# Splitting the Vector engine's second-layer term sums into four parts per tile and re-spacing the first-layer cross matmuls and their evacuation

A Trainium2 kernel in raw Bass, reviewed for correctness before it was run.

## The reference

~~~python
import numpy as np
import jax
import jax.numpy as jnp
def _softmax(x, axis=-1):
    return jax.nn.softmax(x, axis=axis)
def _gelu(x):
    return jax.nn.gelu(x, approximate=True)
def _silu(x):
    return jax.nn.silu(x)
def _sigmoid(x):
    return jax.nn.sigmoid(x)
def _layernorm(x, axis=-1, eps=1e-05):
    m = jnp.mean(x, axis=axis, keepdims=True)
    v = jnp.var(x, axis=axis, keepdims=True)
    return (x - m) / jnp.sqrt(v + eps)
def _scatter_add(tgt, idx, src, axis=0):
    return tgt.at[idx].add(src)
def _segment_sum(src, seg, n):
    return jax.ops.segment_sum(src, seg, n)
kernel_name = 'mk_dlrm_tower_d1_rec_r8_e83bab'
def setup_inputs(seed: int=0):
    np.random.seed(seed)
    _w = jnp.asarray
    def _rec_inputs():
        import jax
        import jax.numpy as jnp
        _tk = jax.random.key(seed)
        dense_ctx = jax.random.normal(jax.random.fold_in(_tk, 190), (512, 16), jnp.float32)
        ids = jnp.stack([jax.random.randint(jax.random.fold_in(_tk, 200 + f), (512,), 0, v, jnp.int32) for f, v in enumerate([1250, 125000, 1000, 1000, 1000, 125000, 1250, 12500, 125000, 1250, 1250, 1000, 1000, 1000, 1000, 12500, 1250, 125000, 12500, 12500, 12500, 12500, 1000, 125000, 125000, 12500, 12500, 1000, 1250, 1250, 12500, 1250, 1000, 1250, 1000, 125000, 1000, 125000, 1000])], axis=1)
        tbl_0 = 0.05 * jax.random.normal(jax.random.fold_in(_tk, 500 + 0), (1250, 16), jnp.float32)
        tbl_1 = 0.05 * jax.random.normal(jax.random.fold_in(_tk, 500 + 1), (125000, 16), jnp.float32)
        tbl_2 = 0.05 * jax.random.normal(jax.random.fold_in(_tk, 500 + 2), (1000, 16), jnp.float32)
        tbl_3 = 0.05 * jax.random.normal(jax.random.fold_in(_tk, 500 + 3), (1000, 16), jnp.float32)
        tbl_4 = 0.05 * jax.random.normal(jax.random.fold_in(_tk, 500 + 4), (1000, 16), jnp.float32)
        tbl_5 = 0.05 * jax.random.normal(jax.random.fold_in(_tk, 500 + 5), (125000, 16), jnp.float32)
        tbl_6 = 0.05 * jax.random.normal(jax.random.fold_in(_tk, 500 + 6), (1250, 16), jnp.float32)
        tbl_7 = 0.05 * jax.random.normal(jax.random.fold_in(_tk, 500 + 7), (12500, 16), jnp.float32)
        tbl_8 = 0.05 * jax.random.normal(jax.random.fold_in(_tk, 500 + 8), (125000, 16), jnp.float32)
        tbl_9 = 0.05 * jax.random.normal(jax.random.fold_in(_tk, 500 + 9), (1250, 16), jnp.float32)
        tbl_10 = 0.05 * jax.random.normal(jax.random.fold_in(_tk, 500 + 10), (1250, 16), jnp.float32)
        tbl_11 = 0.05 * jax.random.normal(jax.random.fold_in(_tk, 500 + 11), (1000, 16), jnp.float32)
        tbl_12 = 0.05 * jax.random.normal(jax.random.fold_in(_tk, 500 + 12), (1000, 16), jnp.float32)
        tbl_13 = 0.05 * jax.random.normal(jax.random.fold_in(_tk, 500 + 13), (1000, 16), jnp.float32)
        tbl_14 = 0.05 * jax.random.normal(jax.random.fold_in(_tk, 500 + 14), (1000, 16), jnp.float32)
        tbl_15 = 0.05 * jax.random.normal(jax.random.fold_in(_tk, 500 + 15), (12500, 16), jnp.float32)
        tbl_16 = 0.05 * jax.random.normal(jax.random.fold_in(_tk, 500 + 16), (1250, 16), jnp.float32)
        tbl_17 = 0.05 * jax.random.normal(jax.random.fold_in(_tk, 500 + 17), (125000, 16), jnp.float32)
        tbl_18 = 0.05 * jax.random.normal(jax.random.fold_in(_tk, 500 + 18), (12500, 16), jnp.float32)
        tbl_19 = 0.05 * jax.random.normal(jax.random.fold_in(_tk, 500 + 19), (12500, 16), jnp.float32)
        tbl_20 = 0.05 * jax.random.normal(jax.random.fold_in(_tk, 500 + 20), (12500, 16), jnp.float32)
        tbl_21 = 0.05 * jax.random.normal(jax.random.fold_in(_tk, 500 + 21), (12500, 16), jnp.float32)
        tbl_22 = 0.05 * jax.random.normal(jax.random.fold_in(_tk, 500 + 22), (1000, 16), jnp.float32)
        tbl_23 = 0.05 * jax.random.normal(jax.random.fold_in(_tk, 500 + 23), (125000, 16), jnp.float32)
        tbl_24 = 0.05 * jax.random.normal(jax.random.fold_in(_tk, 500 + 24), (125000, 16), jnp.float32)
        tbl_25 = 0.05 * jax.random.normal(jax.random.fold_in(_tk, 500 + 25), (12500, 16), jnp.float32)
        tbl_26 = 0.05 * jax.random.normal(jax.random.fold_in(_tk, 500 + 26), (12500, 16), jnp.float32)
        tbl_27 = 0.05 * jax.random.normal(jax.random.fold_in(_tk, 500 + 27), (1000, 16), jnp.float32)
        tbl_28 = 0.05 * jax.random.normal(jax.random.fold_in(_tk, 500 + 28), (1250, 16), jnp.float32)
        tbl_29 = 0.05 * jax.random.normal(jax.random.fold_in(_tk, 500 + 29), (1250, 16), jnp.float32)
        tbl_30 = 0.05 * jax.random.normal(jax.random.fold_in(_tk, 500 + 30), (12500, 16), jnp.float32)
        tbl_31 = 0.05 * jax.random.normal(jax.random.fold_in(_tk, 500 + 31), (1250, 16), jnp.float32)
        tbl_32 = 0.05 * jax.random.normal(jax.random.fold_in(_tk, 500 + 32), (1000, 16), jnp.float32)
        tbl_33 = 0.05 * jax.random.normal(jax.random.fold_in(_tk, 500 + 33), (1250, 16), jnp.float32)
        tbl_34 = 0.05 * jax.random.normal(jax.random.fold_in(_tk, 500 + 34), (1000, 16), jnp.float32)
        tbl_35 = 0.05 * jax.random.normal(jax.random.fold_in(_tk, 500 + 35), (125000, 16), jnp.float32)
        tbl_36 = 0.05 * jax.random.normal(jax.random.fold_in(_tk, 500 + 36), (1000, 16), jnp.float32)
        tbl_37 = 0.05 * jax.random.normal(jax.random.fold_in(_tk, 500 + 37), (125000, 16), jnp.float32)
        tbl_38 = 0.05 * jax.random.normal(jax.random.fold_in(_tk, 500 + 38), (1000, 16), jnp.float32)
        _rk = jax.random.fold_in(_tk, 7)
        W_top1 = 0.05 * jax.random.normal(jax.random.fold_in(_tk, 801), (400, 512), jnp.float32)
        W_top2 = 0.0441942 * jax.random.normal(jax.random.fold_in(_tk, 802), (512, 256), jnp.float32)
        W_top3 = 0.0625 * jax.random.normal(jax.random.fold_in(_tk, 803), (256, 1), jnp.float32)
        b_top1 = jnp.zeros((512,), jnp.float32)
        b_top2 = jnp.zeros((256,), jnp.float32)
        return (dense_ctx, ids, tbl_0, tbl_1, tbl_2, tbl_3, tbl_4, tbl_5, tbl_6, tbl_7, tbl_8, tbl_9, tbl_10, tbl_11, tbl_12, tbl_13, tbl_14, tbl_15, tbl_16, tbl_17, tbl_18, tbl_19, tbl_20, tbl_21, tbl_22, tbl_23, tbl_24, tbl_25, tbl_26, tbl_27, tbl_28, tbl_29, tbl_30, tbl_31, tbl_32, tbl_33, tbl_34, tbl_35, tbl_36, tbl_37, tbl_38, W_top1, b_top1, W_top2, b_top2, W_top3)
    dense_ctx, ids, tbl_0, tbl_1, tbl_2, tbl_3, tbl_4, tbl_5, tbl_6, tbl_7, tbl_8, tbl_9, tbl_10, tbl_11, tbl_12, tbl_13, tbl_14, tbl_15, tbl_16, tbl_17, tbl_18, tbl_19, tbl_20, tbl_21, tbl_22, tbl_23, tbl_24, tbl_25, tbl_26, tbl_27, tbl_28, tbl_29, tbl_30, tbl_31, tbl_32, tbl_33, tbl_34, tbl_35, tbl_36, tbl_37, tbl_38, W_top1, b_top1, W_top2, b_top2, W_top3 = _rec_inputs()
    def _L0_rec_setup():
        import jax, jax.numpy as jnp
        import numpy as np
        B, F0, D = (256, 39, 16)
        CROSS = [128, 128, 128]
        key = jax.random.key(seed)
        k0, k1, k2, k3 = jax.random.split(key, 4)
        inputs = jax.random.normal(k0, (B, F0, D), dtype=jnp.float32)
        f0 = jax.random.normal(k1, (F0 * F0, CROSS[0]), dtype=jnp.float32) * 0.05
        f1 = jax.random.normal(k2, (CROSS[0] * F0, CROSS[1]), dtype=jnp.float32) * 0.05
        f2 = jax.random.normal(k3, (CROSS[1] * F0, CROSS[2]), dtype=jnp.float32) * 0.05
        return {'inputs': inputs, 'f0': f0, 'f1': f1, 'f2': f2}
    _L0_rec_all = _L0_rec_setup()
    _L0_rec_in = {k: v for k, v in _L0_rec_all.items() if k in ('f0', 'f1', 'f2')}
    del _L0_rec_all
    return {'dense_ctx': dense_ctx, 'ids': ids, 'tbl_0': tbl_0, 'tbl_1': tbl_1, 'tbl_2': tbl_2, 'tbl_3': tbl_3, 'tbl_4': tbl_4, 'tbl_5': tbl_5, 'tbl_6': tbl_6, 'tbl_7': tbl_7, 'tbl_8': tbl_8, 'tbl_9': tbl_9, 'tbl_10': tbl_10, 'tbl_11': tbl_11, 'tbl_12': tbl_12, 'tbl_13': tbl_13, 'tbl_14': tbl_14, 'tbl_15': tbl_15, 'tbl_16': tbl_16, 'tbl_17': tbl_17, 'tbl_18': tbl_18, 'tbl_19': tbl_19, 'tbl_20': tbl_20, 'tbl_21': tbl_21, 'tbl_22': tbl_22, 'tbl_23': tbl_23, 'tbl_24': tbl_24, 'tbl_25': tbl_25, 'tbl_26': tbl_26, 'tbl_27': tbl_27, 'tbl_28': tbl_28, 'tbl_29': tbl_29, 'tbl_30': tbl_30, 'tbl_31': tbl_31, 'tbl_32': tbl_32, 'tbl_33': tbl_33, 'tbl_34': tbl_34, 'tbl_35': tbl_35, 'tbl_36': tbl_36, 'tbl_37': tbl_37, 'tbl_38': tbl_38, 'W_top1': W_top1, 'b_top1': b_top1, 'W_top2': W_top2, 'b_top2': b_top2, 'W_top3': W_top3, 'L0_rec_f0': _L0_rec_in['f0'], 'L0_rec_f1': _L0_rec_in['f1'], 'L0_rec_f2': _L0_rec_in['f2']}
def reference(dense_ctx, ids, tbl_0, tbl_1, tbl_2, tbl_3, tbl_4, tbl_5, tbl_6, tbl_7, tbl_8, tbl_9, tbl_10, tbl_11, tbl_12, tbl_13, tbl_14, tbl_15, tbl_16, tbl_17, tbl_18, tbl_19, tbl_20, tbl_21, tbl_22, tbl_23, tbl_24, tbl_25, tbl_26, tbl_27, tbl_28, tbl_29, tbl_30, tbl_31, tbl_32, tbl_33, tbl_34, tbl_35, tbl_36, tbl_37, tbl_38, W_top1, b_top1, W_top2, b_top2, W_top3, L0_rec_f0, L0_rec_f1, L0_rec_f2):
    import jax
    import jax.numpy as jnp
    def _L0_rec_ref(inputs, f0, f1, f2):
        import jax, jax.numpy as jnp
        import numpy as np
        B, F0, D = (256, 39, 16)
        CROSS = [128, 128, 128]
        filters = [f0, f1, f2]
        x0 = inputs
        xk = inputs
        outs = []
        for W in filters:
            b, f, d = x0.shape
            g = xk.shape[1]
            z = jnp.einsum('bfd,bgd->bfgd', x0, xk).reshape(b, f * g, d)
            cur = jnp.einsum('bpd,pm->bmd', z, W)
            outs.append(cur)
            xk = cur
        result = jnp.concatenate(outs, axis=1)
        return jnp.sum(result, axis=-1)
    e = jnp.stack([tbl_0[ids[:, 0]], tbl_1[ids[:, 1]], tbl_2[ids[:, 2]], tbl_3[ids[:, 3]], tbl_4[ids[:, 4]], tbl_5[ids[:, 5]], tbl_6[ids[:, 6]], tbl_7[ids[:, 7]], tbl_8[ids[:, 8]], tbl_9[ids[:, 9]], tbl_10[ids[:, 10]], tbl_11[ids[:, 11]], tbl_12[ids[:, 12]], tbl_13[ids[:, 13]], tbl_14[ids[:, 14]], tbl_15[ids[:, 15]], tbl_16[ids[:, 16]], tbl_17[ids[:, 17]], tbl_18[ids[:, 18]], tbl_19[ids[:, 19]], tbl_20[ids[:, 20]], tbl_21[ids[:, 21]], tbl_22[ids[:, 22]], tbl_23[ids[:, 23]], tbl_24[ids[:, 24]], tbl_25[ids[:, 25]], tbl_26[ids[:, 26]], tbl_27[ids[:, 27]], tbl_28[ids[:, 28]], tbl_29[ids[:, 29]], tbl_30[ids[:, 30]], tbl_31[ids[:, 31]], tbl_32[ids[:, 32]], tbl_33[ids[:, 33]], tbl_34[ids[:, 34]], tbl_35[ids[:, 35]], tbl_36[ids[:, 36]], tbl_37[ids[:, 37]], tbl_38[ids[:, 38]]], axis=1)
    z = _L0_rec_ref(e, L0_rec_f0, L0_rec_f1, L0_rec_f2)
    z = z.reshape(z.shape[0], -1)
    h = jnp.concatenate([z, dense_ctx], axis=1)
    h = jnp.maximum(h @ W_top1 + b_top1, 0.0)
    h = jnp.maximum(h @ W_top2 + b_top2, 0.0)
    y = h @ W_top3
    return y
_drawn_inputs = setup_inputs
def setup_inputs(seed=0):
    import zlib
    import numpy as np
    out = dict(_drawn_inputs(seed))
    spreads = {'b_top1': (0.0, 0.605), 'b_top2': (0.0, 0.28)}
    factors = {'tbl_0': 4.428,
     'tbl_1': 4.865,
     'tbl_2': 4.733,
     'tbl_3': 5.015,
     'tbl_4': 4.989,
     'tbl_5': 5.146,
     'tbl_6': 4.784,
     'tbl_7': 4.786,
     'tbl_8': 4.974,
     'tbl_9': 4.626,
     'tbl_10': 4.823,
     'tbl_11': 4.825,
     'tbl_12': 4.523,
     'tbl_13': 4.582,
     'tbl_14': 4.878,
     'tbl_15': 5.108,
     'tbl_16': 5.24,
     'tbl_17': 4.919,
     'tbl_18': 5.054,
     'tbl_19': 5.012,
     'tbl_20': 4.972,
     'tbl_21': 4.787,
     'tbl_22': 4.655,
     'tbl_23': 4.843,
     'tbl_24': 4.781,
     'tbl_25': 4.454,
     'tbl_26': 4.966,
     'tbl_27': 5.365,
     'tbl_28': 4.726,
     'tbl_29': 4.628,
     'tbl_30': 4.945,
     'tbl_31': 4.504,
     'tbl_32': 5.038,
     'tbl_33': 4.982,
     'tbl_34': 4.643,
     'tbl_35': 4.893,
     'tbl_36': 4.787,
     'tbl_37': 5.076,
     'tbl_38': 5.125,
     'L0_rec_f1': 4.87,
     'L0_rec_f2': 8.0}
    for name, (base, spread) in spreads.items():
        noise = np.random.default_rng([zlib.crc32(name.encode()), seed]).standard_normal(out[name].shape)
        drawn = base * np.exp(spread * noise) if base else spread * noise
        out[name] = jnp.asarray(drawn.astype(out[name].dtype))
    for name, factor in factors.items():
        out[name] = (out[name] * factor).astype(out[name].dtype)
    return out
~~~

## The kernel before

This version passed the check below.

~~~python
from contextlib import ExitStack
import numpy as np
import concourse.bass as bass
from concourse import mybir
from concourse.alu_op_type import AluOpType as ALU
F32 = mybir.dt.float32
F32R = mybir.dt.float32r
I32 = mybir.dt.int32
ACT = mybir.ActivationFunctionType
AX_X = mybir.AxisListType.X
FIELDS = 39
EMB = 16
BATCH = 512
MAPS = 128
P = 128
SAMPLES = P // EMB
TILES = 4
CHUNKS = 4
GROUPS = BATCH // P
GROUP_TILES = TILES * CHUNKS
CHUNK = TILES * P
CHUNK_SAMPLES = TILES * SAMPLES
SHIFTS = (FIELDS + 1) // 2
SHIFT0 = FIELDS - SHIFTS + 1
PAIRS = SHIFTS * FIELDS
CROSS = PAIRS - FIELDS
BLOCK_SHIFTS = P // FIELDS
BLOCK = BLOCK_SHIFTS * FIELDS
PAIR_BLOCKS = -(-SHIFTS // BLOCK_SHIFTS)
def block_shifts(k):
    return range(BLOCK_SHIFTS * k, min(BLOCK_SHIFTS * (k + 1), SHIFTS))
def block_rows(k):
    return len(block_shifts(k)) * FIELDS
BANK_FIELDS = 4
BANKS = -(-FIELDS // BANK_FIELDS)
RING = 5
ACT_BANKS = (0, 2, 3, 5, 6, 8, 9)
DVE_BANKS = (1, 4, 7)
assert sorted(ACT_BANKS + DVE_BANKS) == list(range(BANKS))
def bank_fields(j):
    return range(BANK_FIELDS * j, min(BANK_FIELDS * (j + 1), FIELDS))
ACT_SLOT = {f: n for n, f in enumerate(f for j in ACT_BANKS for f in bank_fields(j))}
DVE_ORDER = [f for j in DVE_BANKS for f in bank_fields(j)]
SLOTS = len(ACT_SLOT) + 2
POS_CROSS1 = (0, 5, 10, 15, 20, 25, 30)
POS_CROSS1_LATE = (8, 12, 16, 20, 23, 27, 30)
POS_C1_HIGH = 32
POS_C1_LOW = 33
POS_TILE_T = 5
POS_ROWS = 28
POS_FIELD_T = (29, 32, 35, 38)
POS_POOLED = 2
POS_CROSS3 = (176, 177, 178, 179, 180, 181)
POS_OUT2 = 180
POS_OUT3 = 182
POS_TOWER1 = (184, 185, 186, 187)
POS_RELU1 = 188
POS_TOWER2 = 190
POS_RELU2 = 191
POS_TOWER3 = 194
POS_Y = 195
FIRST = 4
GATHER_STEPS = 7
MLP1 = 512
MLP2 = 256
DENSE = 16
K_MLP1 = 3
def at(group, per_group, const):
    return group * per_group + const
def cin_program(nc, ids, tables, dense_t, w0_a, w0_b, w1, w2, wt1, bt1, wt2, bt2, wt3, out):
    with ExitStack() as ctx:
        def sb(name, shape, dt=F32):
            return ctx.enter_context(nc.sbuf_tensor(name, shape, dt))
        def sem(name):
            return ctx.enter_context(nc.semaphore(name))
        prod = ctx.enter_context(nc.psum_tensor("prod", [P, RING, 512], F32))
        aux = ctx.enter_context(nc.psum_tensor("aux", [P, 512], F32))
        mid = ctx.enter_context(nc.psum_tensor("mid", [P, 512], F32))
        pool_ps = ctx.enter_context(nc.psum_tensor("pool_ps", [P, 512], F32))
        ids_sb = sb("ids_sb", [P, FIELDS], I32)
        rows = sb("rows", [P, 2 * FIELDS, EMB])
        x_field = sb("x_field", [2 * FIELDS, P * EMB])
        x_col = sb("x_col", [P, CHUNKS, TILES, FIELDS])
        pair_one = sb("pair_one", [BLOCK, 2, CHUNK])
        pairs = sb("pairs", [BLOCK, 2, PAIR_BLOCKS, CHUNK])
        w0_sum = sb("w0_sum", [BLOCK, PAIR_BLOCKS, MAPS])
        w1_h = sb("w1_h", [P, FIELDS * MAPS], F32R)
        w1_l = sb("w1_l", [P, FIELDS * MAPS], F32R)
        w2_sb = sb("w2_sb", [P, FIELDS * MAPS])
        c1_h = sb("c1_h", [P, 2, CHUNK], F32R)
        c1_l = sb("c1_l", [P, 2, CHUNK], F32R)
        terms = sb("terms", [P, 2, SLOTS, MAPS])
        c2 = sb("c2", [P, 2, MAPS])
        x_diag = sb("x_diag", [P, TILES, SAMPLES, FIELDS + 1])
        pooled = sb("pooled", [P, FIELDS + 1, P])
        out1 = sb("out1", [P, P])
        out1_done = sb("out1_done", [P, P])
        out2 = sb("out2", [P, P])
        out3 = sb("out3", [P, P])
        dense_sb = sb("dense_sb", [DENSE, BATCH])
        wt1_sb = sb("wt1_sb", [P, K_MLP1, MLP1])
        wt1_d = sb("wt1_d", [DENSE, MLP1])
        wt2_sb = sb("wt2_sb", [P, MLP1 // P, MLP2])
        wt3_sb = sb("wt3_sb", [P, MLP2 // P])
        bt1_sb = sb("bt1_sb", [P, MLP1 // P])
        bt2_sb = sb("bt2_sb", [P, MLP2 // P])
        h1 = sb("h1", [P, MLP1 // P, P])
        h2 = sb("h2", [P, MLP2 // P, P])
        y_sb = sb("y_sb", [1, BATCH])
        ident = sb("ident", [P, P])
        own = sb("own", [P, SAMPLES])
        warm = sb("warm", [P, 1])
        w1_raw = pooled[:, :, :].rearrange("p f b -> p (f b)")[:, 0:FIELDS * MAPS]
        w0_a_raw = terms[:, 0, 0:PAIR_BLOCKS, :]
        w0_b_raw = terms[:, 0, PAIR_BLOCKS:2 * PAIR_BLOCKS, :]
        ids_loaded = sem("ids_loaded")
        w0_loaded = sem("w0_loaded")
        w1_loaded = sem("w1_loaded")
        w2_loaded = sem("w2_loaded")
        tower_loaded = sem("tower_loaded")
        rows_loaded = sem("rows_loaded")
        rows_doubled = sem("rows_doubled")
        consts_step = sem("consts_step")
        consts_ready = sem("consts_ready")
        w0_zeroed = sem("w0_zeroed")
        w0_ready = sem("w0_ready")
        w1_high = sem("w1_high")
        w1_ready = sem("w1_ready")
        field_t_ready = sem("field_t_ready")
        field_t_copied = sem("field_t_copied")
        tile_t_ready = sem("tile_t_ready")
        x_col_ready = sem("x_col_ready")
        one_loaded = [sem(f"one_loaded_{n}") for n in range(2)]
        other_loaded = [[sem(f"other_loaded_{n}_{k}") for k in range(PAIR_BLOCKS)] for n in range(2)]
        first_pairs_ready = sem("first_pairs_ready")
        pairs_ready = sem("pairs_ready")
        cross1_ready = sem("cross1_ready")
        c1_high = sem("c1_high")
        c1_low = sem("c1_low")
        out1_saved = sem("out1_saved")
        out1_ready = sem("out1_ready")
        prod_ready = sem("prod_ready")
        act_bank_done = sem("act_bank_done")
        dve_unit_done = sem("dve_unit_done")
        c2_ready = sem("c2_ready")
        x_diag_ready = sem("x_diag_ready")
        pool_ready = sem("pool_ready")
        pooled_saved = sem("pooled_saved")
        cross3_ready = sem("cross3_ready")
        out2_ready = sem("out2_ready")
        out3_ready = sem("out3_ready")
        h1_ready = sem("h1_ready")
        h1_saved = sem("h1_saved")
        h2_ready = sem("h2_ready")
        h2_saved = sem("h2_saved")
        y_ready = sem("y_ready")
        y_saved = sem("y_saved")
        y_stored = sem("y_stored")
        def act_count(group, t, n):
            return at(group, len(ACT_BANKS) * GROUP_TILES, len(ACT_BANKS) * t + n)
        def dve_count(group, t, n):
            return at(group, len(DVE_ORDER) * GROUP_TILES, len(DVE_ORDER) * t + n)
        def tile_count(group, t, per_tile=1):
            return at(group, per_tile * GROUP_TILES, per_tile * t)
        def chunk_count(group, c, per_chunk=1):
            return at(group, per_chunk * CHUNKS, per_chunk * c)
        def parity_count(group, c, per_chunk):
            return at(group, per_chunk * CHUNKS // 2, per_chunk * (c // 2 + 1))
        def is_first(group, c):
            return isinstance(group, int) and group == 0 and c == 0
        def wait_pairs(eng, group, c, k):
            if is_first(group, c):
                eng.wait_ge(first_pairs_ready, k + 1)
            else:
                eng.wait_ge(pairs_ready, chunk_count(group, c, PAIR_BLOCKS) + (k + 1 - PAIR_BLOCKS))
        def make_pairs(ns, c, k, done):
            n = block_rows(k)
            ns.tensor_tensor(pairs[0:n, c % 2, k, :], pairs[0:n, c % 2, k, :], pair_one[0:n, c % 2, :],
                             ALU.mult).then_inc(done, 1)
        def comes_late(group, c):
            return c % CHUNKS == 0 or isinstance(group, int) and group == 0 and c == 1
        def pool_products(group, c, i):
            todo = [(c + 1, k) for k in ((1,), (2, 3), (4, 5, 6), ())[i]]
            if i == 0 and comes_late(group, c + 1):
                todo = [(c + 1, 0)] + todo
            if i == TILES - 1 and not comes_late(group, c + 2):
                todo = todo + [(c + 2, 0)]
            return [(chunk, k) for chunk, k in todo if not (is_last(group) and chunk >= CHUNKS)]
        def run(step, eng, before):
            before()
            for t in range(FIRST):
                step(0, t)
            with eng.Fori(0, GROUPS - 1) as group:
                for t in range(FIRST, FIRST + GROUP_TILES):
                    step(group, t)
            for t in range(FIRST, GROUP_TILES):
                step(GROUPS - 1, t)
        def is_last(group):
            return isinstance(group, int) and group == GROUPS - 1
        def is_start(group, t):
            return isinstance(group, int) and group == 0 and t == 0
        block = ctx.enter_context(nc.Block())
        @block.sync
        def _(sp):
            sp.dma_start(ids_sb[:, :], ids[0:P, :]).then_inc(ids_loaded, 16)
            full, rest = (PAIR_BLOCKS - 1) * BLOCK, block_rows(PAIR_BLOCKS - 1)
            sp.dma_start(w0_a_raw[0:BLOCK, 0:PAIR_BLOCKS - 1, :],
                         w0_a[0:full, :].rearrange("(k p) m -> p k m", p=BLOCK)).then_inc(w0_loaded, 16)
            sp.dma_start(w0_a_raw[0:rest, PAIR_BLOCKS - 1, :], w0_a[full:PAIRS, :]).then_inc(w0_loaded, 16)
            sp.dma_start(w0_b_raw[0:BLOCK, 0:PAIR_BLOCKS - 1, :],
                         w0_b[0:full, :].rearrange("(k p) m -> p k m", p=BLOCK)).then_inc(w0_loaded, 16)
            sp.wait_ge(w0_zeroed, 1)
            sp.dma_start(w0_b_raw[0:CROSS - full, PAIR_BLOCKS - 1, :], w0_b[full:CROSS, :]).then_inc(w0_loaded, 16)
            sp.dma_start(w1_raw.rearrange("g (f m) -> g f m", m=MAPS),
                         w1.rearrange("(f g) m -> g f m", g=MAPS)).then_inc(w1_loaded, 16)
            sp.dma_start(w2_sb[:, :].rearrange("g (f m) -> g f m", m=MAPS),
                         w2.rearrange("(f g) m -> g f m", g=MAPS)).then_inc(w2_loaded, 16)
            sp.dma_start(wt1_sb[:, :, :], wt1[0:K_MLP1 * P, :].rearrange("(k p) m -> p k m", p=P)).then_inc(tower_loaded, 16)
            sp.dma_start(wt1_d[:, :], wt1[K_MLP1 * P:, :]).then_inc(tower_loaded, 16)
            sp.dma_start(wt2_sb[:, :, :], wt2.rearrange("(k p) m -> p k m", p=P)).then_inc(tower_loaded, 16)
            sp.dma_start(wt3_sb[:, :], wt3).then_inc(tower_loaded, 16)
            sp.dma_start(bt1_sb[:, :], bt1).then_inc(tower_loaded, 16)
            sp.dma_start(bt2_sb[:, :], bt2).then_inc(tower_loaded, 16)
            sp.dma_start(dense_sb[:, :], dense_t).then_inc(tower_loaded, 16)
            def spread_fields(group, c):
                cols = slice((c % CHUNKS) * CHUNK, (c % CHUNKS + 1) * CHUNK)
                if c % CHUNKS == 0:
                    sp.wait_ge(field_t_copied, at(group, len(POS_FIELD_T), (c // CHUNKS + 1) * len(POS_FIELD_T)))
                elif not (isinstance(group, int) and group == 0 and c < 2):
                    sp.wait_ge(cross1_ready, chunk_count(group, c - 1))
                for r in range(BLOCK_SHIFTS):
                    sp.dma_start(pair_one[r * FIELDS:(r + 1) * FIELDS, c % 2, :],
                                 x_field[0:FIELDS, cols]).then_inc(one_loaded[c % 2], 16)
                for k in range(PAIR_BLOCKS):
                    for r, t in enumerate(block_shifts(k)):
                        sp.dma_start(pairs[r * FIELDS:(r + 1) * FIELDS, c % 2, k, :],
                                     x_field[SHIFT0 + t:SHIFT0 + t + FIELDS, cols]).then_inc(other_loaded[c % 2][k], 16)
            spread_fields(0, 0)
            spread_fields(0, 1)
            with sp.Fori(0, GROUPS - 1) as group:
                sp.wait_ge(rows_loaded, at(group, 16 * FIELDS, 16 * FIELDS))
                sp.dma_start(ids_sb[:, :], ids[bass.ds(group * P + P, P), :]).then_inc(ids_loaded, 16)
                for c in range(2, 2 + CHUNKS):
                    spread_fields(group, c)
            for c in range(2, CHUNKS):
                spread_fields(GROUPS - 1, c)
            sp.wait_ge(y_saved, GROUPS)
            sp.dma_start(out, y_sb[:, :]).then_inc(y_stored, 16)
            sp.wait_ge(y_stored, 16)
        @block.gpsimd
        def _(pool):
            def gather(fields):
                for f in fields:
                    nc.gpsimd.indirect_dma_start(
                        rows[:, f, :], None, tables[f],
                        bass.IndirectOffsetOnAxis(ap=ids_sb[:, f:f + 1], axis=0)).then_inc(rows_loaded, 16)
            def products(group, c, k):
                if k == 0:
                    pool.wait_ge(one_loaded[c % 2], parity_count(group, c, 16 * BLOCK_SHIFTS))
                pool.wait_ge(other_loaded[c % 2][k], parity_count(group, c, 16 * len(block_shifts(k))))
                make_pairs(nc.gpsimd, c, k, pairs_ready)
            def before():
                nc.gpsimd.memset(ident[:, :], 0.0).then_inc(consts_step, 1)
                nc.gpsimd.memset(own[:, :], 1.0).then_inc(consts_step, 1)
                pool.wait_ge(consts_step, 2)
                nc.gpsimd.affine_select(out=ident[:, :], in_=ident[:, :], compare_op=ALU.not_equal, fill=1.0,
                                        base=0, pattern=[[-1, P]], channel_multiplier=1)
                nc.gpsimd.affine_select(out=own[:, :], in_=own[:, :], compare_op=ALU.is_ge, fill=0.0,
                                        base=0, pattern=[[-EMB, SAMPLES]], channel_multiplier=1).then_inc(consts_step, 1)
                pool.wait_ge(consts_step, 3)
                nc.gpsimd.affine_select(out=own[:, :], in_=own[:, :], compare_op=ALU.is_ge, fill=0.0,
                                        base=EMB - 1, pattern=[[EMB, SAMPLES]], channel_multiplier=-1).then_inc(consts_step, 1)
                pool.wait_ge(consts_step, 4)
                nc.gpsimd.tensor_copy(x_diag[:, :, :, FIELDS],
                                      own[:, :].unsqueeze(1).broadcast_to([P, TILES, SAMPLES])).then_inc(consts_ready, 1)
                pool.wait_ge(ids_loaded, 16)
                gather(range(FIELDS))
            per_step = -(-FIELDS // GATHER_STEPS)
            def step(group, t):
                c, i = t // TILES, t % TILES
                gathers = FIRST <= t < FIRST + GATHER_STEPS and not is_last(group)
                if gathers and t == FIRST:
                    pool.wait_ge(ids_loaded, at(group, 16, 32))
                    pool.wait_ge(field_t_ready, at(group, len(POS_FIELD_T), len(POS_FIELD_T)))
                pool.wait_ge(x_col_ready, chunk_count(group, c + 1))
                if not (isinstance(group, int) and group == 0 and t < TILES):
                    pool.wait_ge(pool_ready, tile_count(group, t - TILES + 1))
                nc.gpsimd.tensor_tensor(
                    x_diag[:, i, :, 0:FIELDS],
                    x_col[:, c % CHUNKS, i, 0:FIELDS].unsqueeze(1).broadcast_to([P, SAMPLES, FIELDS]),
                    own[:, :].unsqueeze(2).broadcast_to([P, SAMPLES, FIELDS]), ALU.mult).then_inc(x_diag_ready, 1)
                for chunk, k in pool_products(group, c, i):
                    products(group, chunk, k)
                if gathers:
                    gather(range(FIELDS)[(t - FIRST) * per_step:(t - FIRST + 1) * per_step])
            run(step, pool, before)
        @block.tensor
        def _(pe):
            def field_transposes(group, g, bank):
                pe.wait_ge(consts_ready, 1)
                if g == 0:
                    pe.wait_ge(rows_doubled, at(group, 1, 1))
                    if not (isinstance(group, int) and group == 0):
                        pe.wait_ge(x_col_ready, chunk_count(group, 0))
                elif bank is aux:
                    pe.wait_ge(field_t_copied, at(group, len(POS_FIELD_T), g))
                for d in range(4):
                    mm = pe.matmul(bank[0:2 * FIELDS, d * P:(d + 1) * P], rows[:, :, 4 * g + d], ident[:, :],
                                   start=True, stop=True)
                mm.then_inc(field_t_ready, 1)
            def tile_transposes(group, c):
                pe.wait_ge(consts_ready, 1)
                if c % CHUNKS == 0:
                    pe.wait_ge(field_t_copied, at(group, len(POS_FIELD_T), (c // CHUNKS + 1) * len(POS_FIELD_T)))
                if not is_first(group, c):
                    pe.wait_ge(x_col_ready, chunk_count(group, c))
                for i in range(TILES):
                    cols = (c % CHUNKS * TILES + i) * P
                    mm = pe.matmul(aux[:, i * FIELDS:(i + 1) * FIELDS], x_field[0:FIELDS, cols:cols + P],
                                   ident[0:FIELDS, 0:FIELDS], start=True, stop=True)
                mm.then_inc(tile_t_ready, 1)
            def cross1(group, c, k):
                if k == 0:
                    if is_first(group, c):
                        pe.wait_ge(w0_ready, 1)
                    else:
                        pe.wait_ge(out1_saved, chunk_count(group, c))
                wait_pairs(pe, group, c, k)
                n = block_rows(k)
                mm = pe.matmul(mid[:, :], w0_sum[0:n, k, :], pairs[0:n, c % 2, k, :],
                               start=(k == 0), stop=(k == PAIR_BLOCKS - 1))
                if k == PAIR_BLOCKS - 1:
                    mm.then_inc(cross1_ready, 1)
            def pool_columns(group, t):
                pe.wait_ge(c2_ready, tile_count(group, t + 1, 2))
                pe.wait_ge(x_diag_ready, tile_count(group, t + 1))
                if not is_start(group, t):
                    pe.wait_ge(pooled_saved, tile_count(group, t))
                n = SAMPLES * (FIELDS + 1)
                pe.matmul(pool_ps[:, 0:n], c2[:, t % 2, :],
                          x_diag[:, t % TILES, :, :].rearrange("p b f -> p (b f)"),
                          start=True, stop=True).then_inc(pool_ready, 1)
            def cross3(group, fields):
                if fields[0] == 0:
                    pe.wait_ge(pooled_saved, tile_count(group, GROUP_TILES))
                    pe.wait_ge(w2_loaded, 16)
                for f in fields:
                    mm = pe.matmul(aux[:, 0:P], w2_sb[:, f * MAPS:(f + 1) * MAPS], pooled[:, f, :],
                                   start=(f == 0), stop=(f == FIELDS - 1))
                if fields[-1] == FIELDS - 1:
                    mm.then_inc(cross3_ready, 1)
            def tower1(group, j):
                if j == 0:
                    pe.wait_ge(out3_ready, at(group, 1, 1))
                    pe.wait_ge(out1_ready, at(group, 1, 1))
                    pe.wait_ge(out2_ready, at(group, 1, 1))
                    pe.wait_ge(tower_loaded, 16 * 7)
                cols = slice(j * P, (j + 1) * P)
                for k, z in enumerate((out1_done[:, :], out2[:, :], out3[:, :])):
                    pe.matmul(aux[:, cols], wt1_sb[:, k, cols], z, start=(k == 0), stop=False)
                mm = pe.matmul(aux[:, cols], wt1_d[:, cols], dense_sb[:, bass.ds(group * P, P)],
                               start=False, stop=True)
                if j == MLP1 // P - 1:
                    mm.then_inc(h1_ready, 1)
            def tower2(group):
                pe.wait_ge(h1_saved, at(group, 1, 1))
                for j in range(MLP2 // P):
                    cols = slice(j * P, (j + 1) * P)
                    for k in range(MLP1 // P):
                        mm = pe.matmul(aux[:, cols], wt2_sb[:, k, cols], h1[:, k, :],
                                       start=(k == 0), stop=(k == MLP1 // P - 1))
                mm.then_inc(h2_ready, 1)
            def tower3(group):
                pe.wait_ge(h2_saved, at(group, 1, 1))
                for k in range(MLP2 // P):
                    mm = pe.matmul(aux[0:1, 0:P], wt3_sb[:, k:k + 1], h2[:, k, :],
                                   start=(k == 0), stop=(k == MLP2 // P - 1))
                mm.then_inc(y_ready, 1)
            def before():
                for g in range(4):
                    field_transposes(0, g, prod[:, g, :])
                tile_transposes(0, 0)
                for k in range(PAIR_BLOCKS):
                    cross1(0, 0, k)
            cross3_step = -(-FIELDS // len(POS_CROSS3))
            def step(group, t):
                c, i = t // TILES, t % TILES
                for j in range(BANKS):
                    n = BANKS * t + j
                    if i == 0 and j == 0:
                        pe.wait_ge(c1_low, chunk_count(group, c + 1))
                        if is_start(group, t):
                            pe.wait_ge(w1_ready, 1)
                    if not (isinstance(group, int) and group == 0 and n < RING):
                        tb, jb = (n - RING) // BANKS, (n - RING) % BANKS
                        if jb in ACT_BANKS:
                            pe.wait_ge(act_bank_done, act_count(group, tb, ACT_BANKS.index(jb) + 1))
                        else:
                            pe.wait_ge(dve_unit_done, dve_count(group, tb, BANK_FIELDS * (DVE_BANKS.index(jb) + 1)))
                    fs = bank_fields(j)
                    cols = slice(fs[0] * MAPS, (fs[-1] + 1) * MAPS)
                    bank = prod[:, n % RING, 0:len(fs) * MAPS]
                    high = c1_h[:, c % 2, i * P:(i + 1) * P]
                    low = c1_l[:, c % 2, i * P:(i + 1) * P]
                    pe.matmul(bank, high, w1_h[:, cols], start=True, stop=False)
                    pe.matmul(bank, high, w1_l[:, cols], start=False, stop=False)
                    pe.matmul(bank, low, w1_h[:, cols], start=False, stop=True).then_inc(prod_ready, 1)
                    pos = BANKS * i + j
                    next_chunk = not (is_last(group) and c + 1 >= CHUNKS)
                    if next_chunk:
                        positions = POS_CROSS1_LATE if comes_late(group, c + 1) else POS_CROSS1
                        if pos in positions:
                            cross1(group, c + 1, positions.index(pos))
                        if pos == POS_TILE_T:
                            tile_transposes(group, c + 1)
                    if c % CHUNKS == 2 and pos in POS_FIELD_T and not is_last(group):
                        field_transposes(group + 1, POS_FIELD_T.index(pos), aux)
                    if j == POS_POOLED and not (isinstance(group, int) and group == 0 and t < 2):
                        pool_columns(group, t - 2)
                    if n in POS_CROSS3:
                        first = POS_CROSS3.index(n) * cross3_step
                        cross3(group, range(FIELDS)[first:first + cross3_step])
                    if n in POS_TOWER1:
                        tower1(group, POS_TOWER1.index(n))
                    if n == POS_TOWER2:
                        tower2(group)
                    if n == POS_TOWER3:
                        tower3(group)
            run(step, pe, before)
            last = GROUPS - 1
            pool_columns(last, GROUP_TILES - 2)
            pool_columns(last, GROUP_TILES - 1)
            cross3(last, range(FIELDS))
            for j in range(MLP1 // P):
                tower1(last, j)
            tower2(last)
            tower3(last)
        @block.scalar
        def _(act):
            def copy_fields(group, g, bank):
                if g == 0 and not (isinstance(group, int) and group == 0):
                    act.wait_ge(pairs_ready, chunk_count(group, 0, PAIR_BLOCKS) - PAIR_BLOCKS)
                act.wait_ge(field_t_ready, at(group, 4, g + 1))
                nc.scalar.activation(
                    x_field[:, :].rearrange("f (b d) -> f d b", d=EMB)[:, 4 * g:4 * g + 4, :],
                    bank[0:2 * FIELDS, :].rearrange("f (d b) -> f d b", b=P), ACT.Copy).then_inc(field_t_copied, 1)
            def copy_columns(group, c):
                act.wait_ge(tile_t_ready, chunk_count(group, c + 1))
                nc.scalar.activation(x_col[:, c % CHUNKS, :, :],
                                     aux[:, 0:TILES * FIELDS].rearrange("p (i f) -> p i f", f=FIELDS),
                                     ACT.Copy).then_inc(x_col_ready, 1)
            def c1_highs(group, c):
                act.wait_ge(cross1_ready, chunk_count(group, c + 1))
                nc.scalar.activation(c1_h[:, c % 2, :], mid[:, :], ACT.Copy).then_inc(c1_high, 1)
            def save_pooled(group, t):
                act.wait_ge(pool_ready, tile_count(group, t + 1))
                if t == GROUP_TILES:
                    act.wait_ge(out2_ready, at(group, 1, 1))
                b = SAMPLES * (t % GROUP_TILES)
                nc.scalar.activation(
                    pooled[:, :, b:b + SAMPLES],
                    pool_ps[:, 0:SAMPLES * (FIELDS + 1)].rearrange("g (b f) -> g f b", b=SAMPLES),
                    ACT.Copy).then_inc(pooled_saved, 1)
            def save_out2(group):
                act.wait_ge(pooled_saved, tile_count(group, GROUP_TILES))
                nc.scalar.activation(out2[:, :], pooled[:, FIELDS, :], ACT.Copy).then_inc(out2_ready, 1)
            def before():
                act.wait_ge(consts_ready, 1)
                nc.scalar.activation(warm[:, :], ident[:, 0:1], ACT.Copy)
                for g in range(4):
                    copy_fields(0, g, prod[:, g, :])
                copy_columns(0, 0)
                c1_highs(0, 0)
                act.wait_ge(w0_ready, 1)
            def step(group, t):
                c, i = t // TILES, t % TILES
                for j in range(BANKS):
                    if j in ACT_BANKS:
                        if i == 0 and j == 0:
                            act.wait_ge(x_col_ready, chunk_count(group, c + 1))
                        if j == 0 and not (isinstance(group, int) and group == 0 and t < 2):
                            act.wait_ge(c2_ready, tile_count(group, t - 1, 2))
                        act.wait_ge(prod_ready, tile_count(group, t, BANKS) + (j + 1))
                        for f in bank_fields(j):
                            b = f % BANK_FIELDS
                            a = nc.scalar.activation(
                                terms[:, t % 2, ACT_SLOT[f], :],
                                prod[:, (BANKS * t + j) % RING, b * MAPS:(b + 1) * MAPS], ACT.Copy,
                                scale=x_col[:, c % CHUNKS, i, f:f + 1])
                        a.then_inc(act_bank_done, 1)
                    pos = BANKS * i + j
                    if not (is_last(group) and c + 1 >= CHUNKS):
                        if pos == POS_C1_HIGH:
                            c1_highs(group, c + 1)
                        if pos - 2 == POS_TILE_T:
                            copy_columns(group, c + 1)
                    if c % CHUNKS == 2 and pos - 1 in POS_FIELD_T and not is_last(group):
                        copy_fields(group + 1, POS_FIELD_T.index(pos - 1), aux)
                    if j == POS_POOLED + 2 and not (isinstance(group, int) and group == 0 and t < 2):
                        save_pooled(group, t - 2)
                    if BANKS * t + j == POS_OUT2:
                        save_out2(group)
            run(step, act, before)
            save_pooled(GROUPS - 1, GROUP_TILES - 2)
            save_pooled(GROUPS - 1, GROUP_TILES - 1)
            save_out2(GROUPS - 1)
        @block.vector
        def _(dve):
            def double_rows(group):
                dve.wait_ge(rows_loaded, at(group, 16 * FIELDS, 16 * FIELDS))
                nc.vector.tensor_copy(rows[:, FIELDS:2 * FIELDS, :],
                                      rows[:, 0:FIELDS, :]).then_inc(rows_doubled, 1)
            def c1_lows(group, c):
                dve.wait_ge(c1_high, chunk_count(group, c + 1))
                nc.vector.tensor_tensor(c1_l[:, c % 2, :], mid[:, :], c1_h[:, c % 2, :].bitcast(F32),
                                        ALU.subtract).then_inc(c1_low, 1)
                q = c % CHUNKS
                if q == 0 and c > 0:
                    keep_out1(group)
                    dve.wait_ge(out1_ready, at(group, 1, 1))
                nc.vector.tensor_reduce(out1[:, q * CHUNK_SAMPLES:(q + 1) * CHUNK_SAMPLES],
                                        mid[:, :].rearrange("m (b d) -> m b d", d=EMB), AX_X,
                                        ALU.add).then_inc(out1_saved, 1)
            def keep_out1(group):
                dve.wait_ge(out1_saved, chunk_count(group, CHUNKS))
                nc.vector.tensor_copy(out1_done[:, :], out1[:, :]).then_inc(out1_ready, 1)
            def sum_terms(group, t, half):
                dve.wait_ge(act_bank_done, act_count(group, t + 1, 0))
                dve.wait_ge(dve_unit_done, dve_count(group, t + 1, 0))
                if not (isinstance(group, int) and group == 0 and t < 2):
                    dve.wait_ge(pool_ready, tile_count(group, t - 1))
                cols = slice(half * MAPS // 2, (half + 1) * MAPS // 2)
                nc.vector.tensor_reduce(c2[:, t % 2, cols],
                                        terms[:, t % 2, :, cols].rearrange("p s m -> p m s"), AX_X,
                                        ALU.add).then_inc(c2_ready, 1)
            def save_out3(group):
                dve.wait_ge(cross3_ready, at(group, 1, 1))
                nc.vector.tensor_copy(out3[:, :], aux[:, 0:P]).then_inc(out3_ready, 1)
            def relu(ready, saved, dst, bias, n, group):
                dve.wait_ge(ready, at(group, 1, 1))
                for j in range(n):
                    v = nc.vector.tensor_scalar(dst[:, j, :], aux[:, j * P:(j + 1) * P], bias[:, j:j + 1], 0.0,
                                                ALU.add, ALU.max)
                v.then_inc(saved, 1)
            def save_y(group):
                dve.wait_ge(y_ready, at(group, 1, 1))
                nc.vector.tensor_scalar(y_sb[:, bass.ds(group * P, P)], aux[0:1, 0:P], 1.0, None,
                                        ALU.mult).then_inc(y_saved, 1)
            def before():
                nc.vector.memset(w0_b_raw[:, PAIR_BLOCKS - 1, :], 0.0).then_inc(w0_zeroed, 1)
                full = PAIR_BLOCKS - 1
                dve.wait_ge(w0_zeroed, 1)
                dve.wait_ge(w0_loaded, 16 * 4)
                parts = ((slice(0, BLOCK), slice(0, full)),
                         (slice(0, block_rows(full)), slice(full, PAIR_BLOCKS)))
                for r, k in parts:
                    v = nc.vector.tensor_tensor(w0_sum[r, k, :], w0_a_raw[r, k, :], w0_b_raw[r, k, :], ALU.add)
                v.then_inc(w0_ready, 1)
                dve.wait_ge(w1_loaded, 16)
                nc.vector.tensor_copy(w1_h[:, :], w1_raw).then_inc(w1_high, 1)
                dve.wait_ge(w1_high, 1)
                nc.vector.tensor_tensor(w1_l[:, :], w1_raw, w1_h[:, :].bitcast(F32),
                                        ALU.subtract).then_inc(w1_ready, 1)
                double_rows(0)
                dve.wait_ge(one_loaded[0], 16 * BLOCK_SHIFTS)
                for k in range(PAIR_BLOCKS):
                    dve.wait_ge(other_loaded[0][k], 16 * len(block_shifts(k)))
                    make_pairs(nc.vector, 0, k, first_pairs_ready)
                c1_lows(0, 0)
            def step(group, t):
                c, i = t // TILES, t % TILES
                for j in range(BANKS):
                    if j in DVE_BANKS:
                        if j == DVE_BANKS[0]:
                            dve.wait_ge(x_col_ready, chunk_count(group, c + 1))
                        dve.wait_ge(prod_ready, tile_count(group, t, BANKS) + (j + 1))
                        for f in bank_fields(j):
                            b, n = f % BANK_FIELDS, DVE_ORDER.index(f)
                            src = prod[:, (BANKS * t + j) % RING, b * MAPS:(b + 1) * MAPS]
                            x = x_col[:, c % CHUNKS, i, f:f + 1]
                            acc = terms[:, t % 2, SLOTS - 2 + n % 2, :]
                            if n < 2:
                                v = nc.vector.tensor_scalar(acc, src, x, None, ALU.mult)
                            else:
                                dve.wait_ge(dve_unit_done, dve_count(group, t, n - 1))
                                v = nc.vector.scalar_tensor_tensor(out=acc, in0=src, scalar=x, in1=acc,
                                                                   op0=ALU.mult, op1=ALU.add)
                            v.then_inc(dve_unit_done, 1)
                    if j == 1 and not is_start(group, t):
                        sum_terms(group, t - 1, 0)
                    if j == 5 and not is_start(group, t):
                        sum_terms(group, t - 1, 1)
                    pos = BANKS * i + j
                    if not (is_last(group) and c + 1 >= CHUNKS):
                        if pos == POS_C1_LOW:
                            c1_lows(group, c + 1)
                    if c % CHUNKS == 2 and pos == POS_ROWS and not is_last(group):
                        double_rows(group + 1)
                    n = BANKS * t + j
                    if n == POS_OUT3:
                        save_out3(group)
                    if n == POS_RELU1:
                        relu(h1_ready, h1_saved, h1, bt1_sb, MLP1 // P, group)
                    if n == POS_RELU2:
                        relu(h2_ready, h2_saved, h2, bt2_sb, MLP2 // P, group)
                    if n == POS_Y:
                        save_y(group)
            run(step, dve, before)
            last = GROUPS - 1
            sum_terms(last, GROUP_TILES - 1, 0)
            sum_terms(last, GROUP_TILES - 1, 1)
            keep_out1(last)
            save_out3(last)
            relu(h1_ready, h1_saved, h1, bt1_sb, MLP1 // P, last)
            relu(h2_ready, h2_saved, h2, bt2_sb, MLP2 // P, last)
            save_y(last)
def kernel(**inputs):
    import concourse.bacc as bacc
    from concourse.bass_utils import run_bass_kernel_spmd
    f = np.tile(np.arange(FIELDS), SHIFTS)
    g = (f + SHIFT0 + np.repeat(np.arange(SHIFTS), FIELDS)) % FIELDS
    w0 = np.asarray(inputs["L0_rec_f0"])
    arrays = {
        "ids": np.asarray(inputs["ids"]),
        "dense_t": np.asarray(inputs["dense_ctx"]).T,
        "w0_a": w0[f * FIELDS + g],
        "w0_b": w0[(g * FIELDS + f)[:CROSS]],
        "w1": inputs["L0_rec_f1"],
        "w2": inputs["L0_rec_f2"],
        "wt1": inputs["W_top1"],
        "bt1": np.asarray(inputs["b_top1"]).reshape(MLP1 // P, P).T,
        "wt2": inputs["W_top2"],
        "bt2": np.asarray(inputs["b_top2"]).reshape(MLP2 // P, P).T,
        "wt3": np.asarray(inputs["W_top3"]).reshape(MLP2 // P, P).T,
    }
    for n in range(FIELDS):
        arrays[f"tbl_{n}"] = inputs[f"tbl_{n}"]
    arrays = {n: np.ascontiguousarray(a) for n, a in arrays.items()}
    nc = bacc.Bacc("TRN2", target_bir_lowering=False, num_devices=1)
    ap = {n: nc.dram_tensor(n, a.shape, mybir.dt.from_np(a.dtype), kind="ExternalInput").ap()
          for n, a in arrays.items()}
    out = nc.dram_tensor("y", (1, BATCH), F32, kind="ExternalOutput").ap()
    cin_program(nc, ap["ids"], [ap[f"tbl_{n}"] for n in range(FIELDS)], ap["dense_t"], ap["w0_a"], ap["w0_b"],
                ap["w1"], ap["w2"], ap["wt1"], ap["bt1"], ap["wt2"], ap["bt2"], ap["wt3"], out)
    result = run_bass_kernel_spmd(nc, [arrays], core_ids=[0])
    return result.results[0]["y"].reshape(BATCH, 1)
~~~

## The change

The change smooths the Vector engine's load inside each tile. The reduction of `terms` into `c2` becomes four 32-column pieces, placed after banks 1, 3, 5 and 8 instead of two 64-column pieces after banks 1 and 5. All waits on `c2_ready` count `SUM_PARTS` per tile, and the Vector engine now waits on that semaphore before it reuses its two accumulator slots. The first-layer matmuls of the next chunk are spread slightly later, and the high and low copies of their result move to positions 33 and 35 to match.

~~~diff
--- before.py
+++ after.py
@@ -41,15 +41,17 @@
     return range(BANK_FIELDS * j, min(BANK_FIELDS * (j + 1), FIELDS))
 ACT_SLOT = {f: n for n, f in enumerate(f for j in ACT_BANKS for f in bank_fields(j))}
 DVE_ORDER = [f for j in DVE_BANKS for f in bank_fields(j)]
 SLOTS = len(ACT_SLOT) + 2
-POS_CROSS1 = (0, 5, 10, 15, 20, 25, 30)
-POS_CROSS1_LATE = (8, 12, 16, 20, 23, 27, 30)
-POS_C1_HIGH = 32
-POS_C1_LOW = 33
+POS_CROSS1 = (0, 6, 11, 16, 21, 26, 31)
+POS_CROSS1_LATE = (8, 12, 16, 20, 24, 28, 31)
+POS_C1_HIGH = 33
+POS_C1_LOW = 35
 POS_TILE_T = 5
 POS_ROWS = 28
 POS_FIELD_T = (29, 32, 35, 38)
+SUM_BANKS = (1, 3, 5, 8)
+SUM_PARTS = len(SUM_BANKS)
 POS_POOLED = 2
 POS_CROSS3 = (176, 177, 178, 179, 180, 181)
 POS_OUT2 = 180
 POS_OUT3 = 182
@@ -331,9 +333,9 @@
                                start=(k == 0), stop=(k == PAIR_BLOCKS - 1))
                 if k == PAIR_BLOCKS - 1:
                     mm.then_inc(cross1_ready, 1)
             def pool_columns(group, t):
-                pe.wait_ge(c2_ready, tile_count(group, t + 1, 2))
+                pe.wait_ge(c2_ready, tile_count(group, t + 1, SUM_PARTS))
                 pe.wait_ge(x_diag_ready, tile_count(group, t + 1))
                 if not is_start(group, t):
                     pe.wait_ge(pooled_saved, tile_count(group, t))
                 n = SAMPLES * (FIELDS + 1)
@@ -478,9 +480,9 @@
                     if j in ACT_BANKS:
                         if i == 0 and j == 0:
                             act.wait_ge(x_col_ready, chunk_count(group, c + 1))
                         if j == 0 and not (isinstance(group, int) and group == 0 and t < 2):
-                            act.wait_ge(c2_ready, tile_count(group, t - 1, 2))
+                            act.wait_ge(c2_ready, tile_count(group, t - 1, SUM_PARTS))
                         act.wait_ge(prod_ready, tile_count(group, t, BANKS) + (j + 1))
                         for f in bank_fields(j):
                             b = f % BANK_FIELDS
                             a = nc.scalar.activation(
@@ -523,14 +525,14 @@
                                         ALU.add).then_inc(out1_saved, 1)
             def keep_out1(group):
                 dve.wait_ge(out1_saved, chunk_count(group, CHUNKS))
                 nc.vector.tensor_copy(out1_done[:, :], out1[:, :]).then_inc(out1_ready, 1)
-            def sum_terms(group, t, half):
+            def sum_terms(group, t, part):
                 dve.wait_ge(act_bank_done, act_count(group, t + 1, 0))
                 dve.wait_ge(dve_unit_done, dve_count(group, t + 1, 0))
                 if not (isinstance(group, int) and group == 0 and t < 2):
                     dve.wait_ge(pool_ready, tile_count(group, t - 1))
-                cols = slice(half * MAPS // 2, (half + 1) * MAPS // 2)
+                cols = slice(part * MAPS // SUM_PARTS, (part + 1) * MAPS // SUM_PARTS)
                 nc.vector.tensor_reduce(c2[:, t % 2, cols],
                                         terms[:, t % 2, :, cols].rearrange("p s m -> p m s"), AX_X,
                                         ALU.add).then_inc(c2_ready, 1)
             def save_out3(group):
@@ -572,8 +574,10 @@
                 for j in range(BANKS):
                     if j in DVE_BANKS:
                         if j == DVE_BANKS[0]:
                             dve.wait_ge(x_col_ready, chunk_count(group, c + 1))
+                            if not (isinstance(group, int) and group == 0 and t < 2):
+                                dve.wait_ge(c2_ready, tile_count(group, t - 1, SUM_PARTS))
                         dve.wait_ge(prod_ready, tile_count(group, t, BANKS) + (j + 1))
                         for f in bank_fields(j):
                             b, n = f % BANK_FIELDS, DVE_ORDER.index(f)
                             src = prod[:, (BANKS * t + j) % RING, b * MAPS:(b + 1) * MAPS]
@@ -585,12 +589,10 @@
                                 dve.wait_ge(dve_unit_done, dve_count(group, t, n - 1))
                                 v = nc.vector.scalar_tensor_tensor(out=acc, in0=src, scalar=x, in1=acc,
                                                                    op0=ALU.mult, op1=ALU.add)
                             v.then_inc(dve_unit_done, 1)
-                    if j == 1 and not is_start(group, t):
-                        sum_terms(group, t - 1, 0)
-                    if j == 5 and not is_start(group, t):
-                        sum_terms(group, t - 1, 1)
+                    if j in SUM_BANKS and not is_start(group, t):
+                        sum_terms(group, t - 1, SUM_BANKS.index(j))
                     pos = BANKS * i + j
                     if not (is_last(group) and c + 1 >= CHUNKS):
                         if pos == POS_C1_LOW:
                             c1_lows(group, c + 1)
@@ -606,10 +608,10 @@
                     if n == POS_Y:
                         save_y(group)
             run(step, dve, before)
             last = GROUPS - 1
-            sum_terms(last, GROUP_TILES - 1, 0)
-            sum_terms(last, GROUP_TILES - 1, 1)
+            for part in range(SUM_PARTS):
+                sum_terms(last, GROUP_TILES - 1, part)
             keep_out1(last)
             save_out3(last)
             relu(h1_ready, h1_saved, h1, bt1_sb, MLP1 // P, last)
             relu(h2_ready, h2_saved, h2, bt2_sb, MLP2 // P, last)
~~~

## The check

The check is the build for the chip, then a run in the instruction-level simulator with its race detector on. The run must end, and the outputs must be finite and agree with the reference within bounds. The ways it can end:

A. it passes
B. a data race: two accesses to the same memory (SBUF, PSUM or DRAM) that nothing orders, a PSUM bank conflict among them
C. a semaphore race: a wait that different increments can meet, or an increment or clear that is not ordered with a wait and can change what the wait sees
D. deadlock or hang: instructions wait on each other for ever, whether the build finds the cycle, the simulator stops, or the run times out
E. NaN or inf turns up in an output or on the way
F. wrong values: finite, but they differ from the reference by more than the check allows
G. a read of memory that was never written or still holds another tile's data, or an access out of bounds
H. the build refuses the kernel: no space, an operand or instruction that the hardware rules do not allow, or a check of the builder such as low-precision accumulation
I. the chip stops the program with an error

## The review, before the run

**`terms`, the riskiest buffer.** Step t writes parity t%2, which was last read by the sums of tile t-2. Those sums now run in step t-1 after banks 1, 3, 5 and 8.
- ScalarE writes after `act.wait_ge(c2_ready, tile_count(group, t - 1, SUM_PARTS))`, that is 64·group + 4(t-1). This counts exactly the four parts of every tile up to t-2.
- VectorE writes slots 27 and 28 at bank 1. The old last sum sat at bank 5. The bank 7 units and their `dve_unit_done` waits came after it, so it was covered.
- The new last sum at bank 8 has no unit behind it in its step. The added wait on `c2_ready` at `j == DVE_BANKS[0]` closes that gap. The sum is earlier in the same queue, so the wait cannot block for ever.
- The guard skips only t = 0 and 1 of group 0. At t = 2 the value is 4, which is tile 0 complete.
- In the other direction, `sum_terms` waits for 7 ScalarE banks and 12 Vector units per tile. Both waits are unchanged and are repeated for every part.

**`c2`.** Parts write columns 0–31, 32–63, 64–95 and 96–127. The expression `part * MAPS // SUM_PARTS` evaluates left to right, so coverage is complete and disjoint. Each part waits `pool_ready` ≥ t-1, so the matmul of tile t-2 has finished reading that parity. `pool_columns` waits 4(t+1).

**Counts.** There are 64 tiles of 4 parts, so 256 increments. The last `pool_columns` waits 3·64 + 4·16 = 256. Prologue, loop trips (t = 4..19) and tail join without a gap, and the tail issues all four parts of tile 15. No wait on `c2_ready` still uses the old factor 2.

**Deadlock over the later sum.** TensorE at step t, bank 2 needs the sums of tile t-2, which finish at Vector step t-1, bank 8. That point needs bank 7 of step t-1, whose ring slot was freed by ScalarE bank 2. It also needs `pool_ready` for tiles up to t-4, produced at TensorE step t-2. Everything points backwards.

**`mid`, `c1_h`, `c1_l`.** The last cross matmul is at 31, the ScalarE copy at 33, the Vector subtract and reduce at 35, and the next chunk starts at 40.
- The next group into `mid` still waits `out1_saved`.
- VectorE waits `c1_high` before reading `mid`, so no two engines share that bank.
- The `c1` parity being overwritten belonged to chunk c-1. Both writers have already waited `prod_ready` of chunk c.
- `c1_low` gates the next chunk. VectorE reaches 35 needing only bank 34, which TensorE has already issued.

**Cross matmul positions against pairs.** Pool makes blocks 1 in i=0, 2–3 in i=1 and 4–6 in i=2. The new positions 6, 11, 16, 21, 26, 31 and the late set are never earlier than the old ones. Both tuples still hold seven entries.

**Position 33 in chunk 2.** ScalarE now runs `c1_highs` and then `copy_fields` for g=1 there. TensorE has issued both 31 and 32 by then. Its next transpose at 35 waits only on that copy, so there is no cycle.

**Tower region.** At n = 188 the bank 8 sum precedes `relu`. It needs pools through tile 15, done at TensorE step 17. At n = 195 `c1_lows` precedes `save_y`. It needs ScalarE n = 193 and TensorE n = 191, and neither depends on `save_y`. The next write of `aux` is at position 5 of the following chunk. It comes after TensorE waits for the bank 7 units of n = 197, which lie behind `save_y` in the Vector queue.

**SBUF pairs reuse.** `spread_fields` still waits `cross1_ready` or `field_t_copied`. Chunk 4 reuses parity 0, whose cross matmul finished in chunk 1, well before the copies it waits on.

**Shapes and numerics.** The reduce input is [128, 32, 29], summed over the same 29 slots, so the values are the same. No new buffer, bank or semaphore appears.

The least trusted place is the Vector engine's own reuse of the accumulator slots after the bank 8 sum. The Trainium skill's VectorE page says that queue order alone does not make a same-engine read-after-write safe. For this write-after-read the code adds an explicit wait whose count is right.

Chances: A 92%, B 3%, C 1%, D 2%, E 0.3%, F 0.7%, G 0.3%, H 0.5%, I 0.2%.

Forecast: A

## The result

The version passed the check.

## An earlier try

An earlier version of this change failed with a data race:

~~~text
RaceCondition: Single-core race (core 0)
WRITE(terms) without proper synchronization with prior op READ(terms) which is DVE instruction #43, but this WRITE is only synchronized with DVE instructions through #40.
Prior Instruction I-4741 : DVE TensorReduce wait:S[dve_unit_done]>=12 out=[dt.float32@c2_set+96:[[256, 128], [1, 32]]] in=[dt.float32@terms_set+96:[[7424, 128], [1, 32], [128, 29]]] op=AluOpType.add axis=AxisListType.X  update:S[c2_ready]++1
Current Instruction I-4744 : DVE TensorScalarPtr wait:S[prod_ready]>=22 out=[dt.float32@terms_set+3456:[[7424, 128], [1, 128]]] in=[dt.float32@prod_set+512:[[2560, 128], [1, 128]], dt.float32@x_col_set+82:[[624, 128], [1, 1]]] op0=AluOpType.mult reverse0=False op1=AluOpType.bypass reverse1=False apply_transpose=False is_tensor_scalar_addr=False is_scalar_tensor_tensor=False is_tensor_tensor_scan=False negate_second_output=False  update:S[dve_unit_done]++1
~~~

From that version to this one:

~~~diff
--- before.py
+++ after.py
@@ -575,6 +575,8 @@
                     if j in DVE_BANKS:
                         if j == DVE_BANKS[0]:
                             dve.wait_ge(x_col_ready, chunk_count(group, c + 1))
+                            if not (isinstance(group, int) and group == 0 and t < 2):
+                                dve.wait_ge(c2_ready, tile_count(group, t - 1, SUM_PARTS))
                         dve.wait_ge(prod_ready, tile_count(group, t, BANKS) + (j + 1))
                         for f in bank_fields(j):
                             b, n = f % BANK_FIELDS, DVE_ORDER.index(f)
~~~

## Which parts matter

Each of these was run through the same check:

- the change without its part at lines 482 to 482 (from `act.wait_ge(c2_ready, tile_count(group, t - 1, 2))`) of the kernel before: failed with a data race ("RaceCondition: Single-core race (core 0) / WRITE(terms) without proper synchronization with prior op READ(terms) which is DVE instruction #38, but this WRITE is only synchronized with DVE instructions through #37. / Prior Instruction I-4729 : DVE TensorReduce wait:S[dve_unit_done]>=12 out=[dt.float32@c2_set+64:[[256, 128], [1, 32]]] in=[dt.float32@terms_set+64:[[7424, 128], [1, 32], [128, 29]]] op=AluOpType.add axis=AxisListType.X  update:S[c2_ready]++1")
- the change without its part at lines 576 to 576 (from `dve.wait_ge(prod_ready, tile_count(group, t, BANKS) + (j + 1))`) of the kernel before: failed with a data race ("RaceCondition: Single-core race (core 0) / WRITE(terms) without proper synchronization with prior op READ(terms) which is DVE instruction #43, but this WRITE is only synchronized with DVE instructions through #40. / Prior Instruction I-4741 : DVE TensorReduce wait:S[dve_unit_done]>=12 out=[dt.float32@c2_set+96:[[256, 128], [1, 32]]] in=[dt.float32@terms_set+96:[[7424, 128], [1, 32], [128, 29]]] op=AluOpType.add axis=AxisListType.X  update:S[c2_ready]++1")

## Why

The change adds no buffer or semaphore. It holds because every write that reuses a `terms` half is ordered after all four sums that last read that half.

**VectorE's own write to `terms`, the riskiest place.** Step t writes half t%2, last read by the sums of tile t-2, which run in step t-1. In the kernel before, the last of those sums sat at bank 5 and the four bank 7 units followed it. The last unit, n = 11, waits `dve_count(group, t, n - 1)`, which proves unit n = 9 finished. That unit lies behind the old sum in the queue, so the old sum was covered as a side effect.

Moving the last part to bank 8 removes that cover. The instructions on VectorE can be counted:
- the prologue issues 15: one memset, two adds for `w0_sum`, two instructions for `w1_h` and `w1_l`, one row copy, seven pair products, and a subtract and a reduce;
- step 0 issues its 12 units, #16 to #27;
- step 1 issues units n = 0..3 as #28–#31, part 0 as #32, part 1 as #33, units n = 4..7 as #34–#37, part 2 as #38, units n = 8..11 as #39–#42, and part 3 as #43.

The earlier try's message names a read by #43 and synchronization only through #40. #40 is unit n = 9. The racing write waits `S[prod_ready]>=22`, which is 10·2 + 2, so t = 2, bank 1. Its offset 3456 is 27·128, the first accumulator slot of half 0. This is exactly the first reuse of the half that part 3 of tile 0 had just read.

The line that orders it is `dve.wait_ge(c2_ready, tile_count(group, t - 1, SUM_PARTS))` at `j == DVE_BANKS[0]`. At t = 2 it waits for 4, so all of tile 0. The run without this line fails with the same message as the earlier try, as far as it is printed, so the line decides.

The wait cannot block for ever. The four sums it needs were issued in step t-1, ahead of it in the same queue. A slip to `tile_count(group, t, SUM_PARTS)` would place the waiter at bank 1 before its units, and the holder, the sums of tile t-1, after those units and at banks 3, 5 and 8 of the same step. The waiter would then hold back the work it waits for (not run).

**ScalarE's write to `terms`.** It waits for the same count with the same line. With the old factor 2 left in, t = 2 waits for only two of tile 0's four increments, parts 0 and 1. The run with that slip fails on the read by #38, which is part 2 of tile 0, synchronized through #37, which is unit n = 7. That fits ScalarE's bank 0 write: TensorE issued n = 19 after waiting for the bank 4 units of tile 1, and `prod_ready` carries that on. The message as printed does not show the writing instruction.

**`c2`.** The four column ranges are 0–31, 32–63, 64–95 and 96–127. From tile 2 on, each sum waits `pool_ready` before overwriting a half. `pool_columns` waits `tile_count(group, t + 1, SUM_PARTS)`, and the last call waits 3·64 + 64 = 256, equal to 64 tiles of four increments. Leaving 2 there would make that wait ask for only half of the needed increments (not run). The tail issues all four parts for the last tile; omitting some would leave that wait short (not run).

**`mid`.** The last cross matmul sits at 31, the ScalarE copy at 33 and the VectorE reads at 35. `cross1_ready`, `c1_high` and `out1_saved` still order them, so the order of the accesses to `mid` rests on those waits and not on the positions.

The evidence does not settle what the new positions contribute, since they were not run apart from the rest. It also shows no timing.

## On a chip

The simulator pass says nothing about speed, and no chip run is shown. The Trainium skill's VectorE page measures stale same-engine read-after-write without a semaphore; it gives no measurement for the write-after-read that the new wait orders, so whether silicon would have failed without that wait is open.

## The review in hindsight

The review was right, and the deciding step was the observation that "The new last sum at bank 8 has no unit behind it in its step", followed by "The added wait on `c2_ready` at `j == DVE_BANKS[0]` closes that gap". The earlier try and the run without that line show exactly this gap as the race.

It also explained why the old placement was safe: the bank 7 units and their `dve_unit_done` waits came after the bank 5 sum. The message's numbers #43 and #40 bear this out, since #40 is the unit that the last bank 7 wait proves finished.

On ScalarE it checked that the wait "counts exactly the four parts of every tile up to t-2" and that no wait on `c2_ready` keeps the factor 2. The run with the old factor confirms that this check mattered. It named the accumulator slots as the place of least trust, which is where the earlier try broke. No real flaw shows in the steps the runs touch.

## What to carry to other kernels

When a read moves later in an engine's queue, look for waits that covered it only because they happened to come after it. Find the next write of the same buffer and count which earlier instruction its waits really prove finished, on the same engine as well as on others. When one semaphore gets more increments per tile, recompute every wait on it: one ScalarE wait left at the old factor was enough for a race here.
